# A change to a kernel

A Trainium2 kernel in raw Bass. Each change is traced through the code before it is run; then its result is given, and at the end why.

## The inputs

The reference program's inputs, by name, type and shape:

~~~text
x: float32 [6250, 128]
src: int32 [206250]
dst: int32 [206250]
edge_type_9: int32 [206250]
L0_gnn_W_msg: float32 [128, 128]
L0_gnn_b_msg: float32 [128]
L0_gnn_edge_embed: float32 [9, 128]
L0_gnn_W_ih: float32 [384, 128]
L0_gnn_W_hh: float32 [384, 128]
L0_gnn_b_ih: float32 [384]
L0_gnn_b_hh: float32 [384]
L1_gnn_fc_weight: float32 [128, 128]
L1_gnn_attn: float32 [1, 1, 128]
L1_gnn_eps: float32 [1]
~~~

## The kernel

This version passes the check below. Parts that the changes do not touch are left out, as marked.

~~~python
from contextlib import ExitStack, contextmanager
import concourse.bass as bass
from concourse import mybir
F32 = mybir.dt.float32
F16 = mybir.dt.float16
BF16 = mybir.dt.bfloat16
I32 = mybir.dt.int32
ALU = mybir.AluOpType
ACT = mybir.ActivationFunctionType
AX = mybir.AxisListType
RMAX = bass.bass_isa.ReduceOp.max
P = 128
CHUNK = 7
NC = 4
GROUP = CHUNK * NC
STEP = 4
NS = GROUP // STEP
# ... lines 18 to 22 left out
W = 6
CG = P // W
ROWS = CG * W
GB = ROWS // CG
# ... lines 27 to 36 left out
def graph_layers(nc, x, src, dst, edge_type, W_msg, b_msg, edge_embed, W_ih, W_hh, b_ih, b_hh,
                 fc_weight, attn, eps, out):
    N, D = x.shape
    E = src.shape[0]
    NT = edge_embed.shape[0]
    assert D == P and W_ih.shape == (3 * D, D)
    NG = -(-E // (P * GROUP))
    TILES = NG * GROUP
# ... lines 45 to 49 left out
    MAXB = NG * SPANS
    KW = -(-(MAXB + 1) // P)
    GC = NG - GATHERED
    BESIDE = GATHERED - 1
    CT = GC * GROUP
    CGN = CT // CG
    NBK = -(-CT // ROWS)
    CTX = NBK * P
    LO = P - NT
    HI = -(-N // LO)
    HW = HI * W
# ... lines 61 to 64 left out
    assert N + P <= NPAD + 1 and HW <= 512 and PW <= 512 and NBK <= 16 and 3 * CTX + TILES + -(-TILES // 2) <= N // NODES * D
    assert 4 * CTX + TILES <= NPAD
# ... lines 67 to 69 left out
    first_of = nc.dram_tensor("first_of", [1, P * KW], I32).ap()
    column_of = nc.dram_tensor("column_of", [1, P * KW], I32).ap()
    first_row = nc.dram_tensor("first_row", [1, P * KW], F32).ap()
    dst_rows = nc.dram_tensor("dst_rows", [P, TILES], F32).ap()
    NBT = -(-TILES // P)
    dst_row = nc.dram_tensor("dst_row", [1, NBT * P * P], F32).ap()
    x_rows = nc.dram_tensor("x_rows", [N, 3 * D], BF16).ap()
    src_rows = nc.dram_tensor("src_rows", [P, TILES], I32).ap()
    type_rows = nc.dram_tensor("type_rows", [P, TILES], F16).ap()
    dst_left = nc.dram_tensor("dst_left", [TILES, P], F32).ap()
    with ExitStack() as whole:
# ... lines 81 to 110 left out
        dl = sb("dl", [P, GROUP], F32)
# ... lines 112 to 125 left out
        def column(eng, k):
            return eng.value_load(column_of[:, bass.ds(k, 1)], min_val=0, max_val=TILES - GROUP)
        layer0 = whole.enter_context(ExitStack())
        codes_f = sb("codes_f", [P, HW], F16, layer0)
        iota_h = sb("iota_h", [P, P], F16, layer0)
        x_parts = sb("x_parts", [P, HI, XROW], BF16, layer0)
        first_k = sb("first_k", [P, KW], F32, layer0)
        first_ki = sb("first_ki", [P, KW], I32, layer0)
        column_ki = sb("column_ki", [P, KW], I32, layer0)
# ... lines 135 to 137 left out
        with ExitStack() as ph:
# ... lines 139 to 147 left out
            dst_i = sb("dst_i", [P, TILES], I32, ph)
            dst_t = flat_nodes[:, 3 * CTX:3 * CTX + TILES]
            type_i = sb("type_i", [P, TILES], I32, ph)
            src_i = sums[:, 4 * CTX:4 * CTX + TILES].bitcast(I32)
            type_h = flat_nodes[:, 3 * CTX + TILES:3 * CTX + TILES + -(-TILES // 2)].bitcast(F16)[:, 0:TILES]
            iota_i = sb("iota_i", [P, P], I32, ph)
            codes_i = sb("codes_i", [P, HW], I32, ph)
            row_i = sb("row_i", [P, 2], I32, ph)
# ... lines 156 to 164 left out
            last_past = sb("last_past", [P, KW], F32, ph)
            raw = sb("raw", [P, 8, D], F32, ph)
            bmsg = sb("bmsg", [NT, D], F32, ph)
            far = sb("far", [P, GROUP], F32, ph)
            ext = sb("ext", [P, 2 * NG + 1], F32, ph)
            ext_all = sb("ext_all", [P, 2 * NG + 1], F32, ph)
            span_f = sb("span_f", [P, NG], F32, ph)
            span_i = sb("span_i", [P, NG], I32, ph)
            win_i = sb("win_i", [P, NG], I32, ph)
            low = sb("low", [P, NG], F32, ph)
            step = sb("step", [P, NG], F32, ph)
            nwin = sb("nwin", [P, NG], F32, ph)
            upto = sb("upto", [P, NG], F32, ph)
            unit = sb("unit", [P, NG], F32, ph)
            k_i = sb("k_i", [P, KW], I32, ph)
            k_f = sb("k_f", [P, KW], F32, ph)
            of_k = sb("of_k", [P, 3, KW], F32, ph)
            both = work[:, 0:2 * KW * NG].rearrange("p (u k g) -> p u k g", u=2, g=NG)
            past, prod = both[:, 0, :, :], both[:, 1, :, :]
            t_ps = psum("t_ps", [P, 4, 512], F32, ph)
            w_ps = psum("w_ps", [P, 8, D], F32, ph)
            small_ps = psum("small_ps", [P, 512], F32, ph)
            tiles_set = sem("tiles_set")
            tiles_in = sem("tiles_in")
            edges_in = sem("edges_in")
            stage_set = sem("stage_set")
            stage_in = [sem(f"stage_in{i}") for i in range(2)]
            weights_in = sem("weights_in")
            small_in = sem("small_in")
            iota_done = sem("iota_done")
            zeroed = sem("zeroed")
            select_done = sem("select_done")
            heads_done = sem("heads_done")
            parts_set = sem("parts_set")
            pads_done = sem("pads_done")
            base_done = sem("base_done")
            head_summed = sem("head_summed")
            coding = sem("coding")
            low_done = sem("low_done")
            code_done = sem("code_done")
            kind_done = sem("kind_done")
            left_done = sem("left_done")
            dst_done = sem("dst_done")
            kind_cut = sem("kind_cut")
            turned = sem("turned0")
            turned_out = sem("turned_out")
            hi_cut = sem("hi_cut")
            mid_cut = sem("mid_cut")
            rest_cut = sem("rest_cut")
            lo_cut = sem("lo_cut")
            tables_done = sem("tables_done")
            prep = sem("prep")
            ext_done = sem("ext_done")
            ext_reduced = sem("ext_reduced")
            w_turned = sem("w_turned")
            w_copied = sem("w_copied")
            full = NG - 1
            rem = E - full * P * GROUP
            rp, rl = rem // GROUP, rem % GROUP
            n_edge_dmas = 3 * ((full > 0) + (rp > 0) + (rl > 0))
            bf, br = CT // ROWS, CT % ROWS
            xf, xr = N // LO, N % LO
            half_b = [(0, HI // 2), (HI // 2, HI)]
            def in_banks(b):
                return t_ps[:, b // 4, b % 4 * ROWS:(b % 4 + 1) * ROWS]
            with nc.Block() as block:
                @block.sync
                def _(sp):
                    sp.wait_ge(tiles_set, 1)
                    for j, edges in ((1, dst), (0, src), (2, edge_type)):
                        sp.dma_start(tiles_i[0:ROWS, j, 0:bf, :],
                                     edges[0:bf * ROWS * P].rearrange("(b p e) -> p b e", p=ROWS, e=P)
                                     ).then_inc(tiles_in, 16)
                        if br:
                            sp.dma_start(tiles_i[0:br, j, bf, :],
                                         edges[bf * ROWS * P:CT * P].rearrange("(p e) -> p e", e=P)
                                         ).then_inc(tiles_in, 16)
                    sp.wait_ge(stage_set, 2)
                    for i, (b0, b1) in enumerate(half_b):
                        bm = min(b1, xf)
                        sp.dma_start(stage[0:LO, b0:bm, :],
                                     x[b0 * LO:bm * LO, :].rearrange("(b p) f -> p b f", p=LO)
# ... lines 247 to 267 stand in the diff
                    if br:
                        sp.dma_start(dst_left[bf * ROWS:CT, :], left_f[0:br, bf, :]).then_inc(left_out, 16)
                    sp.wait_ge(dst_done, 1)
                    sp.dma_start(dst_left[CT:TILES, :].rearrange("t e -> (t e)").rearrange("(g p j) -> p g j", p=P,
                                                                                       j=GROUP),
                                 dst_t[:, CT:TILES].rearrange("p (g j) -> p g j", j=GROUP)).then_inc(left_out, 16)
                    sp.dma_start(dst_rows, dst_t[:]).then_inc(dst_out, 16)
                    sp.dma_start(src_rows, src_i[:]).then_inc(dst_out, 16)
                    sp.wait_ge(kind_cut, 1)
                    sp.dma_start(type_rows, type_h[:]).then_inc(dst_out, 16)
                    for i, (b0, b1) in enumerate(half_b):
                        bm = min(b1, xf)
                        sp.wait_ge(lo_cut, i + 1)
                        sp.dma_start(x_rows[b0 * LO:bm * LO, :].rearrange("(b p) f -> p b f", p=LO),
                                     x_parts[0:LO, b0:bm, 0:3 * D]).then_inc(x_out, 16)
                    if xr:
                        sp.dma_start(x_rows[xf * LO:N, :], x_parts[0:xr, xf, 0:3 * D]).then_inc(x_out, 16)
                    sp.wait_ge(tables_done, 3)
                    for to, table_k in ((first_of, first_ki), (column_of, column_ki), (first_row, first_k)):
                        sp.dma_start(to.rearrange("o (p w) -> (o p) w", w=KW), table_k[:]).then_inc(tables_out, 16)
# ... lines 288 to 293 stand in the diff
                    pool.memset(ident[:], 0.0).then_inc(zeroed, 1)
                    pool.memset(head_of[:], 0.0).then_inc(zeroed, 1)
                    pool.memset(spread_of[:], 0.0).then_inc(zeroed, 1)
                    pool.wait_ge(zeroed, 3)
                    pool.affine_select(out=ident[:], in_=ident[:], compare_op=ALU.not_equal, fill=1.0, base=0,
                                       pattern=[[-1, P]], channel_multiplier=1).then_inc(select_done, 1)
                    pool.affine_select(out=head_of[:], in_=head_of[:], compare_op=ALU.not_equal, fill=1.0, base=0,
                                       pattern=[[-CG, GB], [0, CG]], channel_multiplier=1).then_inc(heads_done, 1)
# ... lines 302 to 312 stand in the diff
                    pool.wait_ge(ext_done, 5)
                    pool.partition_all_reduce(ext_all[:], ext[:], P, RMAX).then_inc(ext_reduced, 1)
                @block.scalar
                def _(act):
                    act.dma_start(raw[:, 0, :], W_msg).then_inc(weights_in, 16)
                    act.dma_start(raw[:, 1, :], fc_weight).then_inc(weights_in, 16)
                    act.dma_start(raw[:, 2:5, :], W_ih.rearrange("(g h) k -> h g k", g=3)).then_inc(weights_in, 16)
                    act.dma_start(raw[:, 5:8, :], W_hh.rearrange("(g h) k -> h g k", g=3)).then_inc(weights_in, 16)
                    with nc.allow_non_contiguous_dma(reason="bias columns, 768 elements"):
                        act.dma_start(bih[:], b_ih.rearrange("(g h) -> h g", g=3)).then_inc(small_in, 16)
                        act.dma_start(bhh[:], b_hh.rearrange("(g h) -> h g", g=3)).then_inc(small_in, 16)
                    act.dma_start(table[:], edge_embed).then_inc(small_in, 16)
                    act.dma_start(bmsg[:], b_msg.rearrange("(o f) -> o f", o=1).to_broadcast([NT, D])
                                  ).then_inc(small_in, 16)
                    act.dma_start(a_all[:], attn.rearrange("a b f -> (a b) f").to_broadcast([P, D])
# ... lines 328 to 333 stand in the diff
                        rest = NBK % 4 * ROWS
                        if rest:
                            act.copy(tab[:, j, whole_banks * 4 * ROWS:NBK * ROWS], t_ps[:, whole_banks, 0:rest])
                        act.copy(tab[:, j, 0:whole_banks * 4 * ROWS].rearrange("p (b c) -> p b c", b=whole_banks),
                                 t_ps[:, 0:whole_banks, 0:4 * ROWS]).then_inc(turned_out, 1)
                    def cut_high(i):
                        b0, b1 = half_b[i]
                        act.wait_ge(stage_in[i], 16 * (1 + (i == 1 and xr > 0)))
                        act.copy(x_parts[0:LO, b0:b1, 0:D], stage[0:LO, b0:b1, :]).then_inc(hi_cut, 1)
                    def cut_mid(i):
                        b0, b1 = half_b[i]
                        act.wait_ge(rest_cut, i + 1)
                        act.copy(x_parts[0:LO, b0:b1, D:2 * D], stage[0:LO, b0:b1, :]).then_inc(mid_cut, 1)
                    act.wait_ge(w_turned, 8)
                    act.copy(wT[:, 0:4, :], w_ps[:, 0:4, :]).then_inc(w_copied, 1)
                    act.copy(wT[:, 4:8, :], w_ps[:, 4:8, :]).then_inc(w_copied, 1)
                    act.wait_ge(parts_set, 2)
                    cut_high(0)
                    copy_table(0)
                    cut_high(1)
                    cut_mid(0)
                    copy_table(1)
                    cut_mid(1)
                    copy_table(2)
                @block.tensor
                def _(pe):
                    def turn(what):
                        for b in range(NBK):
                            t = pe.transpose(in_banks(b), what[:, b, :], ident[0:ROWS, 0:ROWS])
                        t.then_inc(turned, 1)
                    pe.wait_ge(weights_in, 64)
                    pe.wait_ge(select_done, 1)
                    for i in range(8):
                        pe.transpose(w_ps[:, i, :], raw[:, i, :], ident[:]).then_inc(w_turned, 1)
                    pe.wait_ge(heads_done, 2)
                    pe.wait_ge(base_done, 2)
                    pe.matmul(small_ps[0:ROWS, 0:NBK], head_of[0:ROWS, :, :].rearrange("p g t -> p (g t)"),
                              base_f[0:ROWS, :], start=True, stop=True).then_inc(head_summed, 1)
                    pe.matmul(small_ps[0:1, 128:128 + NBK * GB], ones[0:ROWS, :],
                              heads[0:ROWS, :, :].rearrange("p b g -> p (b g)"), start=True, stop=True
                              ).then_inc(head_summed, 1)
                    pe.wait_ge(low_done, 1)
                    turn(low_f)
                    pe.wait_ge(base_done, 4)
                    for g in range(GB):
                        mm = pe.matmul(small_ps[0:ROWS, 256 + g * NBK:256 + (g + 1) * NBK],
                                       spread_of[0:ROWS, g, :, :].rearrange("p t d -> p (t d)"),
                                       from_head[0:ROWS, :], start=True, stop=True)
                    mm.then_inc(head_summed, 1)
                    pe.wait_ge(code_done, 1)
                    pe.wait_ge(turned_out, 1)
                    turn(code)
                    pe.wait_ge(kind_done, 1)
                    pe.wait_ge(turned_out, 2)
                    turn(kind_f)
                @block.vector
                def _(dve):
                    last = slice(full * GROUP, TILES)
                    dve.memset(tiles_i[:, :, NBK - 1, :], 0).then_inc(tiles_set, 1)
                    dve.memset(src_i[:, last], 0).then_inc(pads_done, 1)
                    dve.memset(dst_i[:, last], -1).then_inc(pads_done, 1)
                    dve.memset(type_i[:, last], 0).then_inc(pads_done, 1)
                    dve.memset(tab[:, :, CT:], 0.0)
                    dve.memset(ones[:], 1.0)
                    dve.memset(unit[:], 1.0)
                    dve.memset(step[:], 0.0)
                    dve.memset(ext[:], 0.0).then_inc(ext_done, 1)
                    dve.wait_ge(iota_done, 4)
                    dve.tensor_copy(iota_f[:], iota_i[:])
                    dve.tensor_copy(iota_h[:], iota_i[:])
                    dve.tensor_copy(codes_f[:], codes_i[:])
                    dve.tensor_copy(k_f[:], k_i[:])
                    dve.tensor_copy(row_f[:, 0:1], row_i[:, 0:1])
                    dve.tensor_scalar(row_i[:, 1:2], row_i[:, 0:1], 43.0, None, ALU.mult).then_inc(coding, 1)
                    dve.wait_ge(coding, 1)
                    dve.tensor_single_scalar(row_i[:, 1:2], row_i[:, 1:2], 8, ALU.arith_shift_right
                                             ).then_inc(coding, 1)
                    dve.wait_ge(coding, 2)
                    dve.scalar_tensor_tensor(out=row_f[:, 1:2], in0=row_i[:, 1:2], scalar=-float(W),
                                             in1=row_f[:, 0:1], op0=ALU.mult, op1=ALU.add).then_inc(coding, 1)
                    dve.wait_ge(select_done, 1)
# ... lines 415 to 424 left out
                    dve.wait_ge(heads_done, 2)
# ... lines 426 to 475 left out
                    dve.wait_ge(edges_in, 16 * n_edge_dmas)
                    dve.tensor_copy(dst_t[:], dst_i[:]).then_inc(dst_done, 1)
                    dve.tensor_scalar(type_h[:], type_i[:], 0.0, float(NT - 1), ALU.max, ALU.min
# ... lines 479 to 482 left out
                    dve.tensor_reduce(ext[:, NG:2 * NG], dst_t[:].rearrange("p (g j) -> p g j", j=GROUP),
                                      AX.X, ALU.max).then_inc(ext_done, 1)
                    dve.tensor_reduce(ext[:, 0:NG], dst_t[:].rearrange("p (g j) -> p g j", j=GROUP),
# ... lines 486 to 493 left out
                    dve.tensor_reduce(ext[:, full:full + 1], far[:], AX.X, ALU.min).then_inc(ext_done, 1)
# ... lines 495 to 525 left out
                    by_body = [P, KW, NG]
# ... lines 527 to 548 left out
                    dve.tensor_scalar(column_ki[:], of_k[:, 0, :], float(NG - 1), float(GROUP), ALU.min, ALU.mult
# ... lines 550 to 557 left out
        with layer0 as ph:
            cols_sb = work[:, 0:HI * ROWS].bitcast(BF16).rearrange("p (u h c) -> p u h c", u=2, c=ROWS)
            left = sb("left", [P, RING, P], BF16, ph)
            right = sb("right", [P, RING, HW], BF16, ph)
# ... lines 562 to 570 left out
            dst_now = sb("dst_now", [P, GROUP], F32, ph)
            type_now = sb("type_now", [P, GROUP], F16, ph)
# ... lines 573 to 605 left out
            TILE_AT = {SPACE * u + 5 + (SPACE - 6) * n // GROUP: (u, n) for u in range(PER_ROUND) for n in range(GROUP)}
# ... lines 607 to 611 left out
            assert len(TILE_AT) == GROUP * PER_ROUND and max(TILE_AT) < 2 * CG * ROUND
# ... lines 613 to 623 left out
            with nc.Block() as block:
                @block.sync
                def _(sp):
# ... lines 627 to 632 left out
                    with every_left(sp) as k:
                        at_body = sp.snap(body, min_val=0, max_val=P * KW - 1)
# ... lines 635 to 637 left out
                        sp.dma_start(dst_now[:], dst_left[bass.ds(col, GROUP), :].rearrange("t e -> (t e)")
                                     .rearrange("(p j) -> p j", j=GROUP)).then_inc(body_in, 16)
                        sp.dma_start(type_now[:], type_rows[:, bass.ds(col, GROUP)]).then_inc(body_in, 16)
# ... lines 641 to 676 left out
                def _(dve):
                    def columns_of(g, h):
                        dve.tensor_copy(now[:, h, :, :], tab[:, :, bass.ds(CG * g, CG)]).then_inc(now_done, 1)
                    def add_group(g, at):
                        dve.wait_ge(posted, g + 3)
                        dve.wait_ge(added, 2 * g + 2)
                        dve.tensor_tensor(sums[:, bass.ds(at, P)], sums[:, bass.ds(at, P)], out_ps[:, 0:P], ALU.add
                                          ).then_inc(added, 1)
                        dve.tensor_tensor(counts[:, bass.ds(at, P)], counts[:, bass.ds(at, P)],
# ... lines 686 to 715 left out
                    def add_body(j, at, groups):
# ... lines 717 to 719 left out
                        dve.tensor_tensor(sums[:, bass.ds(at, P)], sums[:, bass.ds(at, P)], body_ps[:, 0:P], ALU.add
                                          ).then_inc(body_added, 1)
                        dve.tensor_tensor(counts[:, bass.ds(at, P)], counts[:, bass.ds(at, P)],
# ... lines 723 to 728 left out
                    def make_pair(k, first, p=None, r=None):
                        for h in range(2):
# ... lines 731 to 734 left out
                            at = None if first else base_of(g - 2)
# ... lines 736 to 768 left out
                            if not first:
                                add_group(g - 2, at)
# ... lines 771 to 795 left out
                def _(act):
# ... lines 797 to 804 left out
                    def copy_pair(k, first, p=None, r=None):
                        for h in range(2):
                            g = 2 * k + h
                            for t in range(CG):
# ... lines 809 to 812 left out
                                act.copy(cols_sb[:, h, :, t * W:(t + 1) * W],
                                         c_ps[:, (CG * h + t) % CB, 0:HW].rearrange("p (h d) -> p h d", d=W)
# ... lines 815 to 834 left out
                def _(pe):
# ... lines 836 to 853 left out
                    def sum_tile(j, n):
# ... lines 855 to 860 left out
                        mm = pe.matmul(sum_ps[:, 0:PW], hot[:, c % 2, i, :], got[:, c, i, 0:PW],
                                       start=(n == 0), stop=(n == GROUP - 1))
# ... lines 863 to 872 left out
                    def count_pair(k, first, p=None, r=None):
                        steps = CG - BLOCKS
                        for h in range(2):
                            g = 2 * k + h
                            for t in range(CG):
# ... lines 878 to 881 left out
                                pe.matmul(c_ps[:, (CG * h + t) % CB, 0:HW], left[:, s, :], right[:, s, :],
# ... lines 883 to 910 left out
                    with every_rest(pe) as k:
                        for n in range(GROUP):
# ... lines 913 to 1064 left out
        with ExitStack() as ph:
# ... lines 1066 to 1068 left out
            dst_f = sb("dst_f", [P, TILES], F32, ph)
# ... lines 1070 to 1075 left out
            full_b, last_m = TILES // P, TILES % P
# ... lines 1077 to 1089 left out
            with nc.Block() as block:
# ... lines 1091 to 1115 left out
                def _(pe):
                    pe.sem_inc(p_done, 2)
                    for q in range(NQ):
                        b = q % 2
                        if q == min(2, NQ - 1):
                            pe.wait_ge(d_in, 16)
                            for j in range(NBT):
                                m = min(P, TILES - j * P)
# ... lines 1124 to 1181 left out
        with ExitStack() as ph:
# ... lines 1183 to 1189 left out
            dl_in = sb("dl_in", [P, GROUP], F32, ph)
# ... lines 1191 to 1231 left out
            with nc.Block() as block:
                @block.sync
                def _(sp):
# ... lines 1235 to 1242 left out
                    def load_window(h, at):
                        sp.dma_start(win[:, h, :, :].rearrange("p s f -> p (s f)"), parts[bass.ds(at, P), :]
# ... lines 1245 to 1253 left out
                    with every_body(sp) as k:
# ... lines 1255 to 1260 left out
                        sp.dma_start(dl_in[:], dst_rows[:, bass.ds(col, GROUP)]).then_inc(body_in, 16)
# ... lines 1262 to 1299 left out
                def _(dve):
                    def weigh(c, n):
                        dve.wait_ge(w_done, n + 3)
                        for i in range(STEP):
                            at = c * STEP + i
                            m = dve.tensor_scalar(whot[:, c, i, :], iota_f[:], dl[:, at:at + 1], w_s[:, c, i:i + 1],
# ... lines 1306 to 1323 left out
                    def add_body(at, k):
                        dve.wait_ge(summed, NS * k + NS)
                        dve.tensor_tensor(sums[:, bass.ds(at, P)], sums[:, bass.ds(at, P)],
# ... lines 1327 to 1470 left out
        with ExitStack() as ph:
# ... lines 1472 to 1486 left out
            with nc.Block() as block:
# ... lines 1488 to 1545 left out
                def _(sp):
# ... lines 1547 to 1551 left out
                    for at in range(0, ft, 4):
                        m = min(4, ft - at)
                        wait_for(at + m)
                        sp.dma_start(out[at * NODES:(at + m) * NODES, :].rearrange("(t p) f -> p t f", p=NODES),
                                     nodes[:, at:at + m, :]).then_inc(stored, 16)
# ... lines 1557 to 1562 left out
_INS = ['x', 'src', 'dst', 'edge_type_9', 'L0_gnn_W_msg', 'L0_gnn_b_msg', 'L0_gnn_edge_embed', 'L0_gnn_W_ih',
# ... lines 1564 to 1579 left out
~~~

## The check

Each version is built for the chip and then run in the instruction-level simulator with its race detector on. The run must end, and the outputs must be finite and agree with the reference within bounds. A version can fail by a data race, a semaphore race, a deadlock, NaN or inf, wrong values, a read of memory that it has not written, or a refusal by the build. The simulator fills memory that was never written with NaN and refuses most reads of bytes that still belong to an earlier tile.

## Change 1, to the kernel above

~~~diff
--- before.py
+++ after.py
@@ -247,21 +247,6 @@
                                      ).then_inc(stage_in[i], 16)
                     if xr:
                         sp.dma_start(stage[0:xr, xf, :], x[xf * LO:N, :]).then_inc(stage_in[1], 16)
-                    sp.wait_ge(pads_done, 3)
-                    for tab_i, edges in ((dst_i, dst), (src_i, src), (type_i, edge_type)):
-                        if full:
-                            sp.dma_start(tab_i[:, 0:full * GROUP].rearrange("p (g j) -> p g j", j=GROUP),
-                                         edges[0:full * P * GROUP].rearrange("(g p j) -> p g j", p=P, j=GROUP)
-                                         ).then_inc(edges_in, 16)
-                        at = full * P * GROUP
-                        if rp:
-                            sp.dma_start(tab_i[0:rp, full * GROUP:TILES],
-                                         edges[at:at + rp * GROUP].rearrange("(p j) -> p j", j=GROUP)
-                                         ).then_inc(edges_in, 16)
-                        if rl:
-                            sp.dma_start(tab_i[rp:rp + 1, full * GROUP:full * GROUP + rl],
-                                         edges[at + rp * GROUP:E].rearrange("(p j) -> p j", p=1)
-                                         ).then_inc(edges_in, 16)
                     sp.wait_ge(left_done, 1)
                     sp.dma_start(dst_left[0:bf * ROWS, :].rearrange("(b p) e -> p b e", p=ROWS),
                                  left_f[:, 0:bf, :]).then_inc(left_out, 16)
@@ -288,6 +273,11 @@
                 @block.gpsimd
                 def _(pool):
                     pool.memset(stage[:, HI - 1, :], 0.0).then_inc(stage_set, 1)
+                    pool.iota(iota_i[:], pattern=[[1, P]], base=0, channel_multiplier=0).then_inc(iota_done, 1)
+                    pool.iota(codes_i[:], pattern=[[1, HW]], base=1, channel_multiplier=0).then_inc(iota_done, 1)
+                    pool.iota(row_i[:, 0:1], pattern=[[1, 1]], base=0, channel_multiplier=1).then_inc(iota_done, 1)
+                    pool.iota(k_i[:], pattern=[[1, KW]], base=0, channel_multiplier=KW).then_inc(iota_done, 1)
+                    pool.wait_ge(iota_done, 4)
                     pool.wait_ge(stage_set, 1)
                     pool.memset(stage[96:P, 0:HI - 1, :], 0.0).then_inc(stage_set, 1)
                     pool.wait_ge(stage_set, 2)
@@ -302,11 +292,8 @@
                     pool.affine_select(out=spread_of[:], in_=spread_of[:], compare_op=ALU.not_equal, fill=1.0,
                                        base=0, pattern=[[-CG, GB], [-1, CG], [0, W]], channel_multiplier=1
                                        ).then_inc(heads_done, 1)
-                    pool.iota(iota_i[:], pattern=[[1, P]], base=0, channel_multiplier=0).then_inc(iota_done, 1)
-                    pool.iota(codes_i[:], pattern=[[1, HW]], base=1, channel_multiplier=0).then_inc(iota_done, 1)
-                    pool.iota(row_i[:, 0:1], pattern=[[1, 1]], base=0, channel_multiplier=1).then_inc(iota_done, 1)
-                    pool.iota(k_i[:], pattern=[[1, KW]], base=0, channel_multiplier=KW).then_inc(iota_done, 1)
-                    pool.wait_ge(iota_done, 4)
+                    pool.wait_ge(select_done, 1)
+                    pool.wait_ge(heads_done, 2)
                     pool.memset(x_parts[96:P, :, :].rearrange("p b c -> p (b c)").bitcast(F32), 0.0
                                 ).then_inc(parts_set, 1)
                     pool.wait_ge(parts_set, 1)
@@ -328,6 +315,21 @@
                                   ).then_inc(small_in, 16)
                     act.dma_start(c_x[:], eps.rearrange("(o f) -> o f", o=1).to_broadcast([NODES, 1])
                                   ).then_inc(small_in, 16)
+                    act.wait_ge(pads_done, 3)
+                    for tab_i, edges in ((dst_i, dst), (src_i, src), (type_i, edge_type)):
+                        if full:
+                            act.dma_start(tab_i[:, 0:full * GROUP].rearrange("p (g j) -> p g j", j=GROUP),
+                                         edges[0:full * P * GROUP].rearrange("(g p j) -> p g j", p=P, j=GROUP)
+                                         ).then_inc(edges_in, 16)
+                        at = full * P * GROUP
+                        if rp:
+                            act.dma_start(tab_i[0:rp, full * GROUP:TILES],
+                                         edges[at:at + rp * GROUP].rearrange("(p j) -> p j", j=GROUP)
+                                         ).then_inc(edges_in, 16)
+                        if rl:
+                            act.dma_start(tab_i[rp:rp + 1, full * GROUP:full * GROUP + rl],
+                                         edges[at + rp * GROUP:E].rearrange("(p j) -> p j", p=1)
+                                         ).then_inc(edges_in, 16)
                     def copy_table(j):
                         act.wait_ge(turned, j + 1)
                         whole_banks = NBK // 4
~~~

### Trace

1. The hunks in order.
- Hunk 1 (sync): removes `sp.wait_ge(pads_done, 3)` and the loads into `dst_i`, `src_i`, `type_i` that increment `edges_in`.
- Hunk 2 (gpsimd): puts the four iotas (`iota_i`, `codes_i`, `row_i`, `k_i`) and `pool.wait_ge(iota_done, 4)` directly after the first `stage` memset.
- Hunk 3 (gpsimd): removes them from before the `x_parts` memset; adds `pool.wait_ge(select_done, 1)` and `pool.wait_ge(heads_done, 2)`.
- Hunk 4 (scalar): adds `act.wait_ge(pads_done, 3)` and the same edge loads, after the `small_in` loads.

2. Is `pads_done` still safe? Vector memsets `src_i[:, last]`, `dst_i[:, last]`, `type_i[:, last]`, taking it to 1, 2, 3 with no wait before them. The scalar wait asks for the full 3, so each load into the last group follows its padding, and no cycle runs through it.

3. Is `edges_in` unchanged? The loop makes three trips (`dst_i`, `src_i`, `type_i`), each issuing `(full > 0) + (rp > 0) + (rl > 0)` DMAs. With all three present the total is 48 after trip one, 96 after trip two and 144 after trip three, equal to `16 * n_edge_dmas`. `dve.wait_ge(edges_in, 16 * n_edge_dmas)` asks for the full count; the Trainium skill (DMA: Bandwidth & Descriptors) states that only the full increment means all data landed. Within a trip the destinations are disjoint: columns below `full * GROUP`, then rows `0:rp`, then row `rp`. The dtypes are as before, and the scalar queue already issues plain loads such as `raw[:, 0, :]`.

4. Which waits did the loads inherit on sync? They sat behind `tiles_set >= 1`, `stage_set >= 2` and `pads_done >= 3`. On scalar only the last remains. `tiles_set` is covered, because its memset precedes the pad memsets in the vector queue. `stage_set` guards `stage`, whose declaration is left out. `dst_i` and `type_i` are their own `sb` tensors; `src_i` is `sums[:, 4 * CTX:4 * CTX + TILES]`. Could `stage` overlap it? In the passing version the loads of `x` into `stage` run with no completion wait before the `src_i` loads, and the vector memset of `src_i` waits on nothing from gpsimd. An overlap would already have been an unordered write pair in a version that passed the race detector.

5. Sync later reads `src_i`: `sp.dma_start(src_rows, src_i[:])`. It no longer issues the loads; is the read still ordered? It follows `sp.wait_ge(dst_done, 1)`. `dst_done` comes from `dve.tensor_copy(dst_t[:], dst_i[:])`, which follows the full `edges_in` wait. That wait includes the `src_i` loads and the memset behind `pads_done`. The chain holds whichever queue issues the loads.

6. Did later sync instructions rely on the removed `pads_done` wait? Next come `wait_ge(left_done, 1)`, `wait_ge(dst_done, 1)`, `wait_ge(kind_cut, 1)`, `wait_ge(lo_cut, i + 1)` and `wait_ge(tables_done, 3)`, each guarding its own source. The only padded table that sync reads in the printed lines is `src_i`, settled in step 5.

7. Is `iota_done` disturbed? It still takes four increments, and both gpsimd and vector wait for 4. The iotas read nothing and write four separate tensors, none of them `stage`. Their neighbours are the first `stage` memset and `pool.wait_ge(stage_set, 1)`, which still separates the two memsets. Vector reads them only after `dve.wait_ge(iota_done, 4)`. Vector now passes that wait earlier, before the selects; it still meets `dve.wait_ge(select_done, 1)` and `dve.wait_ge(heads_done, 2)`. The printed copies between the iota wait and `select_done` read only `iota_i`, `codes_i`, `k_i`, `row_i`, `row_f`. Lines 415 to 424, between the two waits, are left out.

8. Can the new gpsimd waits be met? `select_done` gets 1 from the `ident` select; `heads_done` gets 1 from `head_of` and 1 from `spread_of`. All three selects are issued earlier on the same engine behind `pool.wait_ge(zeroed, 3)`, so the values 1 and 2 are reached and are the full printed totals. They replace the old iota wait as the barrier before the `x_parts` memset, which writes a tensor the selects do not touch. `act.wait_ge(parts_set, 2)` still guards the cuts into `x_parts`.

9. Could the scalar stream stall? After the loads it waits on `w_turned >= 8`, which needs `weights_in >= 64` (four loads issued before the new wait) and `select_done`. Neither depends on the edge loads. Sync's `tiles_in` and `stage_in` loads are untouched. No tensor or semaphore is added.

10. No fault follows from the printed lines. The riskiest access is sync's read of `src_i`, now loaded from another queue, closed by `sp.wait_ge(dst_done, 1)` behind the full `edges_in` wait. The residual doubt is lines 415 to 424, which vector reaches with fewer gpsimd instructions implied complete. The forecast is that the version passes.

Verdict before the run: it passes the check (chance of passing: 84 in 100).

### Result

The version passed the check. It also gave the right result on a Trainium2 chip.

## Why change 1 passed

A near version failed with a data race:

~~~text
RaceCondition: Serialization hazard (Pool instruction with Q7 core 6 writing SBUF partitions 96-111 then Pool instruction with Q7 core 0 writing SBUF partitions 96-111): the earlier instruction is Pool instruction #10 and engine Pool is only synchronized with Pool instructions through #5 when the current instruction issues; two Q7 cores both reading, or both writing, the same 16 SBUF partitions at the same time can corrupt data and hang the Pool engine (seen on trn2 hardware). Make the Pool engine wait for the earlier instruction's completion before it issues the current one.
Earlier instruction:
[cut]
~~~

From that version to this one:

~~~diff
--- before.py
+++ after.py
@@ -278,4 +278,5 @@
                     pool.iota(row_i[:, 0:1], pattern=[[1, 1]], base=0, channel_multiplier=1).then_inc(iota_done, 1)
                     pool.iota(k_i[:], pattern=[[1, KW]], base=0, channel_multiplier=KW).then_inc(iota_done, 1)
+                    pool.wait_ge(iota_done, 4)
                     pool.wait_ge(stage_set, 1)
                     pool.memset(stage[96:P, 0:HI - 1, :], 0.0).then_inc(stage_set, 1)
~~~

The fragile place is the gpsimd stream, where the four iotas now come just before `pool.memset(stage[96:P, 0:HI - 1, :], 0.0)`. `pool.wait_ge(iota_done, 4)` keeps them apart.

The deciding rule comes from the message: two Q7 cores must not both write, or both read, the same 16 SBUF partitions at once. It is stated by partitions, so separate tensors do not help. In the near version, core 6 wrote partitions 96-111 in #10 and core 0 wrote them in the current instruction, with Pool synchronized only through #5. The pair is likely one of the iotas, then the `stage[96:P]` memset, and #5 is likely the first `stage` memset, the one `pool.wait_ge(stage_set, 1)` covers.

The Trainium skill (GPSIMD Engine Reference) agrees that consecutive Pool instructions are no barrier between cores.

In the original kernel only the first `stage` memset preceded this one, and `stage_set` covered it. There, the iota wait stood before the `x_parts[96:P, :, :]` memset. Now `select_done` and `heads_done` likely do that job; no run of a version without them is shown. No chip run of the near version is shown.

The trace in hindsight. The outcome was reached without the real cause. Step 7 cleared the iotas as writing "four separate tensors, none of them `stage`". That is true, but the hazard goes by partitions. Its "neighbours are ... `pool.wait_ge(stage_set, 1)`" is false: `pool.wait_ge(iota_done, 4)` follows the `k_i` iota, and that line decides the case. Step 8 called the new waits a barrier but closed on tensors too. Step 10 ranked the `src_i` read riskiest and did not name the `stage[96:P]` memset. Step 3's 48, 96, 144 recount correctly. Step 4 rested on the left-out `stage` declaration, on vector issue order and on the passing version. Step 7 left open the vector lines before `heads_done`. The pass bore out neither doubt.

To carry over. When gpsimd instructions are moved in front of one that starts at a non-zero partition, such as `stage[96:P]`, check that a completion wait or an explicit drain covers every earlier Pool instruction in which another Q7 core writes those partitions (or reads them, if the current one reads them), even in other tensors. A wait on an older instruction's semaphore does not cover the newly inserted ones.
